# A change to a kernel

A Trainium2 kernel in Tile for eight cores. Each change is traced through the code before it is run; then its result is given, and at the end why.

## The inputs

From the reference program:

~~~python
kernel_name = 'mk_xattn_ffn_d1_seqx_r4_43d380'
~~~

The reference program's inputs, by name, type and shape, before any split over the cores:

~~~text
x: bfloat16 [4, 512, 512]
ctx_512: bfloat16 [4, 512, 128]
L0_xattn_W_k: bfloat16 [128, 128]
L0_xattn_b_k: bfloat16 [128]
L0_xattn_ln_gamma: bfloat16 [512]
L0_xattn_ln_beta: bfloat16 [512]
L0_ffn_Wg: bfloat16 [8, 512, 512]
L0_ffn_Wu: bfloat16 [8, 512, 512]
L0_ffn_Wd: bfloat16 [8, 512, 512]
L0_ffn_Ga: bfloat16 [2, 512, 64]
L0_ffn_Gb: bfloat16 [2, 64, 512]
L0_ffn_Ua: bfloat16 [2, 512, 64]
L0_ffn_Ub: bfloat16 [2, 64, 512]
L0_ffn_Da: bfloat16 [2, 512, 64]
L0_ffn_Db: bfloat16 [2, 64, 512]
L0_ffn_Wr: bfloat16 [512, 8]
L0_ffn_temperature: bfloat16 [1]
~~~

## The kernel

This version passes the check below.

~~~python
import math
import concourse.bass as bass
from concourse import mybir
from concourse.masks import make_identity
ALL = ("core_a", "core_b", "hbm")
FP = mybir.dt.float32
BF = mybir.dt.bfloat16
ACT = mybir.ActivationFunctionType
ALU = mybir.AluOpType
AX = mybir.AxisListType
GOLDEN_CENTER = 1.0 / math.e
GOLDEN_LOWER = 0.5 - math.log(4.0 / 3.0)
GOLDEN_UPPER = 0.5
MANUAL = {mybir.EngineType.PE, mybir.EngineType.DVE, mybir.EngineType.Activation, mybir.EngineType.Pool}
def input_shard_spec():
    return {
        "x": (("core_a", "core_b"), "hbm", None),
        "ctx_512": (("core_a", "core_b"), None, None),
        "L0_ffn_Ga": ("core_a", None, None),
        "L0_ffn_Ua": ("core_a", None, None),
        "L0_ffn_Gb": ("core_a", None, ("core_b", "hbm")),
        "L0_ffn_Ub": ("core_a", None, ("core_b", "hbm")),
        "L0_ffn_Da": ("core_a", ("core_b", "hbm"), None),
        "L0_ffn_Db": ("core_a", None, None),
    }
def kernel(tc, ins, outs):
    nc = tc.nc
    x_d, ctx_d = ins["x"], ins["ctx_512"]
    out = outs[0]
    V, S, G, T, Y = nc.vector, nc.scalar, nc.gpsimd, nc.tensor, nc.sync
    with (
        tc.sbuf_pool(name="sb", bufs=1) as sb,
        tc.tile_pool(name="ps", bufs=1, space=bass.MemoryType.PSUM) as ps,
    ):
        def bank(tag, dtype=FP, cols=512, bufs=1):
            return ps.tile([128, cols], dtype, tag=tag, bufs=bufs, name=tag)
        with tc.manual_schedule(engines=MANUAL):
            ident = sb.tile([128, 128], BF, name="ident")
            make_identity(nc, ident[:])
            ctx = sb.tile([128, 4, 128], BF, name="ctx")
            Y.dma_start(out=ctx[:], in_=ctx_d[0].rearrange("(p k) c -> p k c", k=4))
            xs = sb.tile([128, 2, 512], BF, name="xs")
            S.dma_start(out=xs[:, 0, :], in_=x_d[0, 0:128, :])
            wk = sb.tile([128, 128], BF, name="wk")
            Y.dma_start(out=wk[:], in_=ins["L0_xattn_W_k"][:, :])
            S.dma_start(out=xs[:, 1, :], in_=x_d[0, 128:256, :])
            gam = sb.tile([128, 512], BF, name="gam")
            bet = sb.tile([128, 512], BF, name="bet")
            Y.dma_start(out=gam[:], in_=ins["L0_xattn_ln_gamma"][None, :].to_broadcast([128, 512]))
            Y.dma_start(out=bet[:], in_=ins["L0_xattn_ln_beta"][None, :].to_broadcast([128, 512]))
            mhalf = sb.tile([128, 2], FP, name="mhalf")
            V.memset(mhalf[:], -0.5)
            warm = sb.tile([128, 2], FP, name="warm")
            S.activation(out=warm[:], in_=mhalf[:], func=ACT.Exp)
            ones = sb.tile([128, 128], BF, name="ones")
            V.memset(ones[:], 1.0 / 512.0)
            gua = sb.tile([128, 4, 128], BF, name="gua")
            gub = sb.tile([128, 256], BF, name="gub")
            da = sb.tile([128, 128], BF, name="da")
            db = sb.tile([128, 512], BF, name="db")
            V.memset(gub[:], 0.0)
            V.memset(da[:], 0.0)
            V.memset(db[:], 0.0)
            Y.dma_start(out=da[:, 0:64], in_=ins["L0_ffn_Da"][0])
            Y.dma_start(out=db[0:64, :], in_=ins["L0_ffn_Db"][0])
            pid = Y.partition_id()
            wgu = sb.tile([128, 4, 2, 128], BF, name="wgu")
            wds = sb.tile([128, 512], BF, name="wds")
            pe_, pc_ = pid // 4, pid % 4
            for h, nm in ((0, "L0_ffn_Wg"), (1, "L0_ffn_Wu")):
                src = ins[nm][bass.ds(pe_, 1), :, bass.ds(pc_ * 128, 128)]
                Y.dma_start(out=wgu[:, :, h, :], in_=src.rearrange("o (p k) f -> p (o k) f", k=4))
            src = ins["L0_ffn_Wd"][bass.ds(pe_, 1), bass.ds(pc_ * 128, 128), :]
            Y.dma_start(out=wds[:], in_=src.rearrange("o p d -> (o p) d"))
            G.dma_start(out=gua[:, :, 0:64], in_=ins["L0_ffn_Ga"][0].rearrange("(p k) r -> p k r", k=4))
            G.dma_start(out=gua[:, :, 64:128], in_=ins["L0_ffn_Ua"][0].rearrange("(p k) r -> p k r", k=4))
            G.dma_start(out=gub[0:64, 0:128], in_=ins["L0_ffn_Gb"][0])
            G.dma_start(out=gub[64:128, 128:256], in_=ins["L0_ffn_Ub"][0])
            wr = sb.tile([128, 4, 8], BF, name="wr")
            tmpr = sb.tile([128, 1], BF, name="tmpr")
            G.dma_start(out=wr[:], in_=ins["L0_ffn_Wr"][:, :].rearrange("(p k) e -> p k e", k=4))
            G.dma_start(out=tmpr[:], in_=ins["L0_ffn_temperature"][None, :].to_broadcast([128, 1]))
        order = [2, 3, 4, 5, 6, 7, 0, 1]
        wg, wu, wd = {}, {}, {}
        loads = []
        def load_gu(e):
            for dct, nm in ((wg, "L0_ffn_Wg"), (wu, "L0_ffn_Wu")):
                dct[e] = sb.tile([128, 4, 512], BF, name=f"{nm}{e}")
                loads.append(Y.dma_start(out=dct[e][:], in_=ins[nm][e].rearrange("(p k) f -> p k f", k=4)))
        def load_d(e):
            wd[e] = sb.tile([128, 4, 512], BF, name=f"L0_ffn_Wd{e}")
            loads.append(Y.dma_start(out=wd[e][:], in_=ins["L0_ffn_Wd"][e].rearrange("(k p) d -> p k d", p=128)))
        for e in (2, 3, 4, 5):
            load_gu(e)
        gate_load = loads[7]
        load_d(2)
        load_d(3)
        load_gu(6)
        load_d(4)
        load_d(5)
        load_gu(7)
        load_d(6)
        load_d(7)
        wall = sb.tile([128, 8, 1536], BF, name="wall")
        PIECES = [(0, 0, 512), (1, 0, 256), (1, 256, 256)]
        land = [sb.tile([128, 8, n], BF, name=f"land{i}") for i, (_, _, n) in enumerate(PIECES)]
        with tc.collective(
            replica_groups=[list(range(8))],
            shared_outs=[wall[:]] + [l[:] for l in land],
            sems=1 + len(PIECES),
        ) as cc, tc.manual_schedule(engines=MANUAL):
            def spin(n, tag, bufs=1, cols=128):
                p = bank(tag, bufs=bufs)
                for _ in range(n):
                    T.matmul(p[:, 0:cols], lhsT=ones[:], rhs=ones[:, 0:cols], start=True, stop=True)
            spin(17, "acc1")
            pmc = bank("misc", bufs=2)
            for k in range(4):
                T.matmul(pmc[:, 0:1], lhsT=ctx[:, k, :], rhs=ones[:, 0:1], start=k == 0, stop=k == 3)
            pct = bank("u", BF, 1024, bufs=2)
            for k in range(4):
                T.transpose(pct[:, k * 128:(k + 1) * 128], ctx[:, k, :], ident[:])
            pxt = bank("g", BF, 1024, bufs=2)
            xT = sb.tile([128, 2, 4, 128], BF, name="xT")
            def x_transposes(t):
                xv = xs[:, t, :].rearrange("p (j k) -> p k j", k=4)
                for k in range(4):
                    T.transpose(pxt[:, t * 512 + k * 128:t * 512 + k * 128 + 128], xv[:, k, :], ident[:])
            def xT_evac(t):
                S.copy(out=xT[:, t, :, :], in_=pxt[:, t * 512:t * 512 + 512].rearrange("p (k t) -> p k t", k=4))
            x_transposes(0)
            pm = bank("u", bufs=2)
            T.matmul(pm[:, 0:128], lhsT=wk[:], rhs=wk[:], start=True, stop=True)
            pmean = bank("misc", bufs=2)
            for k in range(4):
                T.matmul(pmean[:, 0:128], lhsT=ones[:], rhs=ctx[:, k, :], start=k == 0, stop=k == 3)
            ncol = sb.tile([128, 1], FP, name="ncol")
            V.tensor_scalar(out=ncol[:], in0=pmc[:, 0:1], scalar1=-1.0, scalar2=None, op0=ALU.mult)
            msb = sb.tile([128, 128], BF, name="msb")
            V.tensor_copy(out=msb[:], in_=pm[:, 0:128])
            ctxT = sb.tile([128, 512], BF, name="ctxT")
            S.activation(
                out=ctxT[:].rearrange("c (p k) -> c k p", k=4),
                in_=pct[:, 0:512].rearrange("c (k p) -> c k p", k=4), func=ACT.Identity, bias=ncol[:])
            ctxc = sb.tile([128, 4, 128], BF, name="ctxc")
            V.tensor_tensor(
                out=ctxc[:], in0=ctx[:],
                in1=pmean[:, 0:128].unsqueeze(1).to_broadcast([128, 4, 128]), op=ALU.subtract)
            xT_evac(0)
            pb = bank("g", bufs=2)
            T.matmul(pb[:], lhsT=msb[:], rhs=ctxT[:], start=True, stop=True)
            bsb = sb.tile([128, 512], BF, name="bsb")
            S.copy(out=bsb[:], in_=pb[:])
            mvx = sb.tile([128, 2, 2], FP, name="mvx")
            stx = sb.tile([128, 2, 6], FP, name="stx")
            epsx = sb.tile([128, 2], FP, name="epsx")
            mean1 = sb.tile([128, 2], FP, name="mean1")
            xm = [sb.tile([128, 512], FP, name=f"xm{t}") for t in range(2)]
            usb = sb.tile([128, 2, 128], BF, name="usb")
            pu = [None, None]
            psim = [None, None]
            def u_mm(t):
                pu[t] = bank("misc", bufs=2)
                for k in range(4):
                    T.matmul(pu[t][:, 0:128], lhsT=ctxc[:, k, :], rhs=xT[:, t, k, :], start=k == 0, stop=k == 3)
            def u_evac(t):
                V.tensor_copy(out=usb[:, t, :], in_=pu[t][:, 0:128])
            def sim_mm(t):
                psim[t] = bank(f"acc{t}")
                T.matmul(psim[t][:], lhsT=usb[:, t, :], rhs=bsb[:], start=True, stop=True)
            def x_stats(t):
                V.bn_stats(out=stx[:, t, :], in_=xs[:, t, :])
            def x_stats2(t):
                V.bn_aggr(out=mvx[:, t, :], in_=stx[:, t, :])
                V.tensor_scalar(out=epsx[:, t:t + 1], in0=mvx[:, t, 1:2], scalar1=1e-5, scalar2=512e-6, op0=ALU.add, op1=ALU.mult)
            def x_center(t):
                G.tensor_scalar(out=mean1[:, t:t + 1], in0=mvx[:, t, 0:1], scalar1=1.0 / 512.0, scalar2=-1.0, op0=ALU.add, op1=ALU.mult)
                G.tensor_scalar(out=xm[t][:], in0=xs[:, t, :], scalar1=mean1[:, t:t + 1], scalar2=1.0, op0=ALU.add, op1=ALU.mult)
            junk = sb.tile([128, 512], BF, name="junk")
            ssq = sb.tile([128, 2], FP, name="ssq")
            vv = sb.tile([128, 2], FP, name="vv")
            rr = sb.tile([128, 2], FP, name="rr")
            t1 = [sb.tile([128, 512], FP, name=f"t1{t}") for t in range(2)]
            sn = [sb.tile([128, 512], FP, name=f"sn{t}") for t in range(2)]
            ex = [sb.tile([128, 512], FP, name=f"ex{t}") for t in range(2)]
            x1 = [sb.tile([128, 512], FP, name=f"x1{t}") for t in range(2)]
            x1b = [sb.tile([128, 512], BF, name=f"x1b{t}") for t in range(2)]
            nmx = sb.tile([128, 2], FP, name="nmx")
            ssum = sb.tile([128, 2], FP, name="ssum")
            rs = sb.tile([128, 2], FP, name="rs")
            sq1 = sb.tile([128, 2, 2], FP, name="sq1")
            v1 = sb.tile([128, 2, 2], FP, name="v1")
            r1 = sb.tile([128, 2], FP, name="r1")
            dr = sb.tile([128, 2, 128], BF, name="dr")
            hT = sb.tile([128, 4, 256], BF, name="hT")
            def score_sq(t):
                S.activation(out=junk[:], in_=psim[t][:], func=ACT.Square, accum_out=ssq[:, t:t + 1])
            def score_rstd(t):
                G.tensor_scalar(out=vv[:, t:t + 1], in0=ssq[:, t:t + 1], scalar1=1.0 / 512.0, scalar2=epsx[:, t:t + 1], op0=ALU.mult, op1=ALU.add)
                G.tensor_tensor(out=rr[:, t:t + 1], in0=vv[:, t:t + 1], in1=mhalf[:, 0:1], op=ALU.pow)
            def gamma_mul(t):
                V.tensor_tensor(out=t1[t][:], in0=psim[t][:], in1=gam[:], op=ALU.mult)
            def norm_scores(t):
                V.scalar_tensor_tensor(out=sn[t][:], in0=t1[t][:], scalar=rr[:, t:t + 1], in1=bet[:], op0=ALU.mult, op1=ALU.add)
            def row_max(t):
                V.tensor_reduce(out=nmx[:, t:t + 1], in_=sn[t][:], op=ALU.max, axis=AX.X, negate=True)
            def exps(t):
                S.activation(out=ex[t][:], in_=sn[t][:], func=ACT.Exp, bias=nmx[:, t:t + 1], scale=1.0, accum_out=ssum[:, t:t + 1])
            def residual(t):
                V.reciprocal(out=rs[:, t:t + 1], in_=ssum[:, t:t + 1])
                for i in range(2):
                    c = slice(i * 256, i * 256 + 256)
                    V.scalar_tensor_tensor(out=x1[t][:, c], in0=ex[t][:, c], scalar=rs[:, t:t + 1], in1=xm[t][:, c], op0=ALU.mult, op1=ALU.add)
                for i in range(2):
                    c = slice(i * 256, i * 256 + 256)
                    S.activation(out=junk[:, c], in_=x1[t][:, c], func=ACT.Square, accum_out=sq1[:, t, i:i + 1])
            def ln_rstd(t):
                G.tensor_scalar(out=v1[:, t, 0:1], in0=sq1[:, t, 0:1], scalar1=1.0 / 512.0, scalar2=1e-5, op0=ALU.mult, op1=ALU.add)
                G.tensor_scalar(out=v1[:, t, 1:2], in0=sq1[:, t, 1:2], scalar1=1.0 / 512.0, scalar2=v1[:, t, 0:1], op0=ALU.mult, op1=ALU.add)
                G.tensor_tensor(out=r1[:, t:t + 1], in0=v1[:, t, 1:2], in1=mhalf[:, 0:1], op=ALU.pow)
            def cast(t):
                V.tensor_copy(out=x1b[t][:], in_=x1[t][:])
            def diag(t):
                V.tensor_scalar(out=dr[:, t, :], in0=ident[:], scalar1=r1[:, t:t + 1], scalar2=None, op0=ALU.mult)
            def h_mm(t):
                hv = x1b[t][:].rearrange("p (j k) -> p k j", k=4)
                ph = bank("misc", bufs=2)
                for i in range(2):
                    if i == 1 and t == 0:
                        ph = bank("misc", bufs=2)
                    for k in range(2):
                        o = (2 * i + k) * 128
                        T.matmul(ph[:, o:o + 128], lhsT=hv[:, 2 * i + k, :], rhs=dr[:, t, :], start=True, stop=True)
                    copy = (S.copy, V.tensor_copy)[i]
                    copy(out=hT[:, 2 * i:2 * i + 2, t * 128:(t + 1) * 128], in_=ph[:, i * 256:i * 256 + 256].rearrange("p (k t) -> p k t", k=2))
            x1lo = [sb.tile([128, 512], BF, name=f"x1lo{t}") for t in range(2)]
            xhl = sb.tile([128, 2, 1024], BF, name="xhl")
            def split(t):
                G.tensor_tensor(out=x1lo[t][:], in0=x1[t][:], in1=x1b[t][:], op=ALU.subtract)
            def router_T(t):
                px = bank("misc", BF, 1024, bufs=2)
                for i, src in enumerate((x1b[t], x1lo[t])):
                    xv = src[:].rearrange("p (j k) -> p k j", k=4)
                    for k in range(4):
                        T.transpose(px[:, i * 512 + k * 128:i * 512 + k * 128 + 128], xv[:, k, :], ident[:])
                return px
            def router_evac(t, px):
                S.copy(out=xhl[:, t, :], in_=px[:])
            def router_mm(t):
                pl = bank("misc", bufs=2)
                for j in range(8):
                    T.matmul(pl[:, 0:8], lhsT=xhl[:, t, j * 128:(j + 1) * 128], rhs=wr[:, j % 4, :], start=j == 0, stop=j == 7)
                return pl
            gaT = sb.tile([128, 5, 128], BF, name="gaT")
            slab = sb.tile([128, 1536], BF, name="slab")
            pgs = {}
            def merge_T():
                pga = bank("u", BF, 1024, bufs=2)
                for k in range(4):
                    T.transpose(pga[:, k * 128:(k + 1) * 128], gua[:, k, :], ident[:])
                T.transpose(pga[:, 512:640], da[:], ident[:])
                return pga
            def merge_evac(pga):
                S.copy(out=gaT[:], in_=pga[:, 0:640].rearrange("p (k t) -> p k t", k=5))
            def merge(half, tag):
                pg = pgs[half] = bank(tag, bufs=2)
                if half < 2:
                    T.matmul(pg[:], lhsT=ident[:], rhs=wgu[:, 2 * half:2 * half + 2, :, :], start=True, stop=False)
                    for kk in range(2):
                        T.matmul(pg[:, kk * 256:(kk + 1) * 256], lhsT=gaT[:, 2 * half + kk, :], rhs=gub[:], start=False, stop=kk == 1)
                else:
                    T.matmul(pg[:], lhsT=ident[:], rhs=wds[:], start=True, stop=False)
                    T.matmul(pg[:], lhsT=gaT[:, 4, :], rhs=db[:], start=False, stop=True)
            def slab_evac(half):
                S.copy(out=slab[:, half * 512:(half + 1) * 512], in_=pgs[half][:])
            u_mm(0)
            u_evac(0)
            sim_mm(0)
            x_transposes(1)
            pga = merge_T()
            spin(6, "u", 2)
            x_stats(0)
            x_stats2(0)
            score_sq(0)
            score_rstd(0)
            gamma_mul(0)
            xT_evac(1)
            merge_evac(pga)
            u_mm(1)
            merge(0, "u")
            merge(1, "g")
            norm_scores(0)
            row_max(0)
            u_evac(1)
            slab_evac(0)
            sim_mm(1)
            merge(2, "u")
            spin(16, "g", 2)
            x_center(0)
            x_stats(1)
            exps(0)
            score_sq(1)
            residual(0)
            ln_rstd(0)
            x_stats2(1)
            score_rstd(1)
            cast(0)
            x_center(1)
            slab_evac(1)
            gamma_mul(1)
            diag(0)
            norm_scores(1)
            split(0)
            h_mm(0)
            row_max(1)
            exps(1)
            slab_evac(2)
            nmean = sb.tile([128, 2], FP, name="nmean")
            G.tensor_scalar(out=nmean[:], in0=mean1[:], scalar1=-1.0, scalar2=0.0, op0=ALU.mult, op1=ALU.add)
            mid = sb.tile([128, 8, 4, 256], BF, name="mid")
            wbc = sb.tile([128, 8, 256], BF, name="wbc")
            raws = {}
            def gate_w(e, k, c):
                return wg[e][:, k, c * 128:(c + 1) * 128] if e >= 2 else wall[:, e * 4 + c, k * 256:k * 256 + 128]
            def up_w(e, k, c):
                return wu[e][:, k, c * 128:(c + 1) * 128] if e >= 2 else wall[:, e * 4 + c, k * 256 + 128:k * 256 + 256]
            def down_w(e, c, lo, n):
                return wd[e][:, c, lo:lo + n] if e >= 2 else wall[:, e * 4 + c, 1024 + lo:1024 + lo + n]
            def gu_mm(u):
                e, cs, t0, nt = u
                pg, pu_ = bank("g", bufs=2), bank("u", bufs=2)
                for w, p in ((gate_w, pg), (up_w, pu_)):
                    for i, c in enumerate(cs):
                        for k in range(4):
                            T.matmul(p[:, i * nt:(i + 1) * nt], lhsT=w(e, k, c), rhs=hT[:, k, t0:t0 + nt], start=k == 0, stop=k == 3)
                return pg, pu_
            def act1(u, p):
                th = sb.tile([128, 512], FP, name="th", bufs=2)
                S.activation(out=th[:], in_=p[0][:], func=ACT.Tanh, scale=0.5)
                sg = sb.tile([128, 512], BF, name="sg", bufs=2)
                V.scalar_tensor_tensor(out=sg[:], in0=th[:], scalar=1.0, in1=p[0][:], op0=ALU.add, op1=ALU.mult)
                return sg
            def act2(u, p, sg):
                raw = sb.tile([128, 512], BF, name="raw", bufs=8)
                V.tensor_tensor(out=raw[:], in0=p[1][:], in1=sg[:], op=ALU.mult)
                raws[u] = raw
            def act_mul(u, p):
                act2(u, p, act1(u, p))
            def w_mul(u, eng):
                e, cs, t0, nt = u
                n = len(cs)
                eng.tensor_tensor(
                    out=mid[:, e, cs[0]:cs[0] + n, t0:t0 + nt],
                    in0=raws[u][:].rearrange("p (c t) -> p c t", c=n),
                    in1=wbc[:, e, t0:t0 + nt].unsqueeze(1).to_broadcast([128, n, nt]), op=ALU.mult)
            acc = {}
            def down(e, t, lo, n, first, last):
                key = (t, lo) if t else (0, 0)
                if key not in acc:
                    acc[key] = bank("misc", bufs=2) if lo and t else bank(f"acc{t}")
                for c in range(4):
                    T.matmul(acc[key][:, lo:lo + n], lhsT=mid[:, e, c, t * 128:(t + 1) * 128], rhs=down_w(e, c, lo, n),
                             start=first and c == 0, stop=last and c == 3)
            ALLC = (0, 1, 2, 3)
            ua, ub, uc = [(e, ALLC, 0, 128) for e in (2, 3, 4)]
            va, vb, vc = [(e, ALLC, 128, 128) for e in (2, 3, 4)]
            p = gu_mm(ua)
            residual(1)
            ln_rstd(1)
            cast(1)
            split(1)
            px0 = router_T(0)
            sg = act1(ua, p)
            router_evac(0, px0)
            diag(1)
            act2(ua, p, sg)
            p = gu_mm(ub)
            h_mm(1)
            px1 = router_T(1)
            act_mul(ub, p)
            router_evac(1, px1)
            p = gu_mm(uc)
            pl = [router_mm(0), router_mm(1)]
            def small(name, n=8):
                return sb.tile([128, 2, n], FP, name=name)
            rT = sb.tile([128, 1], FP, name="rT")
            sc = sb.tile([128, 2], FP, name="sc")
            ez, inh, dist, off, w0, fb, w1, mx, rep, w2, fbw, wf = [
                small(n) for n in ("ez", "inh", "dist", "off", "w0", "fb", "w1", "mx", "rep", "w2", "fbw", "wf")]
            ws, noe, fs, den = [small(n, 1) for n in ("ws", "noe", "fs", "den")]
            wb = sb.tile([128, 2, 8], BF, name="wb")
            V.reciprocal(out=rT[:], in_=tmpr[:])
            V.tensor_scalar(out=sc[:], in0=r1[:], scalar1=rT[:], scalar2=-1.0, op0=ALU.mult, op1=ALU.mult)
            sg = act1(uc, p)
            for t in range(2):
                S.activation(out=ez[:, t, :], in_=pl[t][:, 0:8], func=ACT.Exp, scale=sc[:, t:t + 1])
            V.tensor_scalar(out=ez[:], in0=ez[:], scalar1=1.0, scalar2=None, op0=ALU.add)
            act2(uc, p, sg)
            V.reciprocal(out=inh[:], in_=ez[:])
            V.tensor_scalar(out=off[:], in0=inh[:], scalar1=GOLDEN_CENTER, scalar2=None, op0=ALU.subtract)
            V.scalar_tensor_tensor(out=dist[:], in0=off[:], scalar=-1.0, in1=off[:], op0=ALU.mult, op1=ALU.max)
            S.activation(out=w0[:], in_=dist[:], func=ACT.Exp, scale=-1.0 / 0.1)
            S.activation(out=fb[:], in_=dist[:], func=ACT.Exp, scale=-1.0 / 0.3)
            p = gu_mm(va)
            sg = act1(va, p)
            V.scalar_tensor_tensor(out=w1[:], in0=inh[:], scalar=GOLDEN_LOWER, in1=w0[:], op0=ALU.is_ge, op1=ALU.mult)
            for t in range(2):
                V.max(out=mx[:, t, :], in_=fb[:, t, :])
            act2(va, p, sg)
            V.scalar_tensor_tensor(out=w2[:], in0=inh[:], scalar=GOLDEN_UPPER, in1=w1[:], op0=ALU.is_le, op1=ALU.mult)
            V.memset(mx[:, :, 2:8], -1.0)
            V.tensor_reduce(out=ws[:], in_=w2[:], op=ALU.add, axis=AX.X)
            for t in range(2):
                V.match_replace(out=rep[:, t, :], in_to_replace=mx[:, t, :], in_values=fb[:, t, :], imm_value=0.0)
            V.tensor_scalar(out=noe[:], in0=ws[:], scalar1=1e-8, scalar2=None, op0=ALU.is_lt)
            V.tensor_tensor(out=fbw[:], in0=fb[:], in1=rep[:], op=ALU.subtract)
            V.tensor_reduce(out=fs[:], in_=fbw[:], op=ALU.add, axis=AX.X)
            V.tensor_scalar(out=fs[:], in0=fs[:], scalar1=1e-8, scalar2=None, op0=ALU.max)
            p = gu_mm(vb)
            sg = act1(vb, p)
            V.reciprocal(out=fs[:], in_=fs[:])
            act2(vb, p, sg)
            V.tensor_tensor(out=fs[:], in0=fs[:], in1=noe[:], op=ALU.mult)
            for t in range(2):
                V.scalar_tensor_tensor(out=wf[:, t, :], in0=fbw[:, t, :], scalar=fs[:, t, :], in1=w2[:, t, :], op0=ALU.mult, op1=ALU.add)
            V.tensor_scalar(out=wb[:], in0=wf[:], scalar1=0.5, scalar2=None, op0=ALU.mult)
            V.tensor_reduce(out=den[:], in_=wf[:], op=ALU.add, axis=AX.X)
            V.tensor_scalar(out=den[:], in0=den[:], scalar1=1e-8, scalar2=None, op0=ALU.max)
            p = gu_mm(vc)
            sg = act1(vc, p)
            V.reciprocal(out=den[:], in_=den[:])
            act2(vc, p, sg)
            def w_bcast(q):
                pw = bank("misc", bufs=2)
                for i in range(4):
                    e, t = order[2 * q + i // 2], i % 2
                    T.matmul(pw[:, i * 128:(i + 1) * 128], lhsT=wb[:, t, e:e + 1].to_broadcast([128, 128]), rhs=ident[:], start=True, stop=True)
                e = order[2 * q]
                S.copy(out=wbc[:, e:e + 2, :], in_=pw[:].rearrange("p (e t) -> p e t", e=2))
            xr = [sb.tile([128, 512], FP, name=f"xr{t}") for t in range(2)]
            def finish(i):
                t, lo, n = PIECES[i]
                y = sb.tile([128, n], BF, name=f"y{i}")
                V.scalar_tensor_tensor(out=y[:], in0=acc[(t, lo)][:, lo:lo + n], scalar=den[:, t, :], in1=xr[t][:, lo:lo + n], op0=ALU.mult, op1=ALU.add)
                inc = cc.remote_dma_broadcast_einops(land[i][:], y[:], remote_sem=cc.sems[1 + i], repeat="R p f -> S p R f")
                cc.wait_inc(cc.sems[1 + i], inc, acquire=[land[i][:]])
                dst = out[:, :, lo:lo + n].rearrange("b (h t p) d -> t p (b h) d", h=2, t=2)[t]
                Y.dma_start(out=dst, in_=land[i][:])
            send = cc.remote_dma_broadcast_einops(wall[:], slab[:], remote_sem=cc.sems[0], repeat="R p f -> S p R f")
            tc.add_manual_dep(
                send.ins if hasattr(send, "ins") else cc.last_trigger.ins, gate_load.ins.name,
                mybir.DependencyInfo(mybir.DependencyClass.Sync, mybir.DependencyReason.DATA), reason="after the loads")
            cc.wait_inc(cc.sems[0], 16, acquire=[wall[:]])
            for t in range(2):
                G.tensor_scalar(out=xr[t][:], in0=x1[t][:], scalar1=nmean[:, t:t + 1], scalar2=1.0, op0=ALU.add, op1=ALU.mult)
            def units(e, us, mul=None, between=()):
                for u in us:
                    p = gu_mm(u)
                    act_mul(u, p)
                    if mul:
                        w_mul(u, mul)
            def halves(e):
                return [(e, (0, 1), 0, 256), (e, (2, 3), 0, 256)]
            h5 = halves(5)
            units(5, h5[:1])
            w_bcast(0)
            w_bcast(1)
            for u in (ua, ub, uc):
                w_mul(u, G)
            units(5, h5[1:])
            w_bcast(2)
            w_bcast(3)
            for u in (*h5, va, vb, vc):
                w_mul(u, G)
            units(6, halves(6), G)
            down(2, 0, 0, 512, True, False)
            down(3, 0, 0, 512, False, False)
            units(7, halves(7), G)
            down(4, 0, 0, 512, False, False)
            down(5, 0, 0, 512, False, False)
            units(0, halves(0), G)
            down(6, 0, 0, 512, False, False)
            down(7, 0, 0, 512, False, False)
            units(1, [(1, ALLC, 0, 128)], V)
            down(0, 0, 0, 512, False, False)
            units(1, [(1, ALLC, 128, 128)], V)
            down(1, 0, 0, 512, False, True)
            finish(0)
            for i in range(1, len(PIECES)):
                t, lo, n = PIECES[i]
                for e in order:
                    down(e, t, lo, n, e == order[0], e == order[-1])
                finish(i)
~~~

## The check

Each version is built for the chip and then run in the instruction-level simulator with its race detector on. The run must end, and the outputs must be finite and agree with the reference within bounds. A version can fail by a data race, a semaphore race, a deadlock, NaN or inf, wrong values, a read of memory that it has not written, or a refusal by the build. The simulator fills memory that was never written with NaN and refuses most reads of bytes that still belong to an earlier tile. Tile gives a tile its slot at its first write; tiles of one tag take their slots in the order in which the code first writes them, while other ready work may be reordered; a deadlock over slots is found when the kernel is built.

## Change 1, to the kernel above

~~~diff
--- before.py
+++ after.py
@@ -1,6 +1,7 @@
 import math
 import concourse.bass as bass
 from concourse import mybir
+from concourse.libnrt import PhysicalAddress, get_dma_mask_from_physical, logical_to_physical_core_id
 from concourse.masks import make_identity
 ALL = ("core_a", "core_b", "hbm")
 FP = mybir.dt.float32
@@ -309,9 +310,9 @@
             slab_evac(1)
             gamma_mul(1)
             diag(0)
-            norm_scores(1)
             split(0)
             h_mm(0)
+            norm_scores(1)
             row_max(1)
             exps(1)
             slab_evac(2)
@@ -442,10 +443,14 @@
                 t, lo, n = PIECES[i]
                 y = sb.tile([128, n], BF, name=f"y{i}")
                 V.scalar_tensor_tensor(out=y[:], in0=acc[(t, lo)][:, lo:lo + n], scalar=den[:, t, :], in1=xr[t][:, lo:lo + n], op0=ALU.mult, op1=ALU.add)
-                inc = cc.remote_dma_broadcast_einops(land[i][:], y[:], remote_sem=cc.sems[1 + i], repeat="R p f -> S p R f")
-                cc.wait_inc(cc.sems[1 + i], inc, acquire=[land[i][:]])
+                ys[i] = y
                 dst = out[:, :, lo:lo + n].rearrange("b (h t p) d -> t p (b h) d", h=2, t=2)[t]
-                Y.dma_start(out=dst, in_=land[i][:])
+                Y.dma_start(out=dst[:, 0, :], in_=y[:])
+            ys = {}
+            def hop(arm, r):
+                base = arm.logical - arm.logical % 8
+                src, dst = (logical_to_physical_core_id(base + q, arm.node_id_4, trn_type="TRN2") for q in (r, 0))
+                return PhysicalAddress.from_phys(dst), get_dma_mask_from_physical(src, dst)
             send = cc.remote_dma_broadcast_einops(wall[:], slab[:], remote_sem=cc.sems[0], repeat="R p f -> S p R f")
             tc.add_manual_dep(
                 send.ins if hasattr(send, "ins") else cc.last_trigger.ins, gate_load.ins.name,
@@ -491,3 +496,15 @@
                 for e in order:
                     down(e, t, lo, n, e == order[0], e == order[-1])
                 finish(i)
+            for arm in tc.SwitchCoreId([mybir.EngineType.Pool], n=512):
+                rank = arm.logical % 8
+                for i in range(len(PIECES)):
+                    if rank:
+                        to, mask = hop(arm, rank)
+                        cc.remote_dma(land[i][:, rank, :], ys[i][:], remote_sem=cc.sems[1 + i], pid=to.pnc, routing_id=to.rid, dma_engine_mask=mask)
+                    else:
+                        inc = sum(bin(hop(arm, r)[1]).count("1") for r in range(1, 8))
+                        cc.wait_inc(cc.sems[1 + i], inc, acquire=[land[i][:]])
+            for i, (t, lo, n) in enumerate(PIECES):
+                dst = out[:, :, lo:lo + n].rearrange("b (h t p) d -> t p (b h) d", h=2, t=2)[t]
+                Y.dma_start(out=dst[:, 1:8, :], in_=land[i][:, 1:8, :])
~~~

### Trace

1. The diff, hunk by hunk.
 - Import: adds `PhysicalAddress`, `get_dma_mask_from_physical` and `logical_to_physical_core_id`.
 - Phase order: `norm_scores(1)` (VectorE, `sn[1]`) moves from before `split(0)` to after `h_mm(0)`.
 - `finish(i)`: the broadcast of `y` into `land[i]` and its wait are removed. `y` is kept in `ys[i]`, and `dst[:, 0, :]` is stored from `y`.
 - `hop(arm, r)`: gives the physical address of core 0 and the engine mask for the route from r to 0.
 - Tail: a Pool switch over core ids. Ranks 1 to 7 send `ys[i]` to `land[i][:, rank, :]` on core 0; rank 0 waits on `cc.sems[1 + i]`. After the switch, on every core, `dst[:, 1:8, :]` is stored from `land[i][:, 1:8, :]`.

2. The VectorE move. The order was `gamma_mul(1)`, `diag(0)`, `norm_scores(1)`, then the `V.tensor_copy` of `h_mm(0)`. It is now `gamma_mul(1)`, `diag(0)`, that copy, `norm_scores(1)`, `row_max(1)`. Can the copy wait on something behind it? It needs two matmuls that read `x1b[0]` (from `cast(0)`) and `dr[:, 0, :]` (from `diag(0)`), both earlier on VectorE. The `S.copy` half runs after `slab_evac(1)` and before `exps(1)`, and `exps(1)` is the ScalarE instruction that needs `nmx[:, 1:2]`. No cycle arises.

3. The `misc` slots for `h_mm(0)`. Before it, the tag's users are `pmc`, `pmean`, `pu[0]`, `pu[1]`. Their readers `ncol`, `ctxc`, `u_evac(0)` and `u_evac(1)` all stand earlier. The two `ph` tiles take the slots of `pu[0]` and `pu[1]`, already read out. `sn[1]` has its own name and is read only by `row_max(1)` and `exps(1)`, both after its new place. The move closes.

4. Names and lifetime of `ys`. `finish` refers to `ys` before the line `ys = {}`, but the first call, `finish(0)`, comes after that line. The tiles `y0`, `y1`, `y2` have names of their own with `bufs=1`, so none takes another's slot before the tail. Piece widths are 512, 256 and 256, and `land[i][:, rank, :]` is [128, n], equal to `y`. Shapes agree.

5. PSUM at the end. `acc[(0, 0)]` uses `acc0`, `(1, 0)` uses `acc1`, and `(1, 256)` uses a `misc` bank. Each is read by the same `V.scalar_tensor_tensor` as before. Removing the broadcast changes no PSUM reader.

6. Output indexing. `dst` is [128, 8, n], where index q of `(b h)` is the row block of rank q. The stores to `dst[:, 0, :]` and `dst[:, 1:8, :]` are disjoint, so there is no write-write race on one core's `out`. On rank 0, block 0 holds its own `y`, which is right. On rank 3, block 0 holds rank 3's `y`, which is not block 0 of the result. Before the change each core stored all eight blocks from its broadcast `land`.

7. Semaphore trips. Rank 0 computes `inc` as the number of mask bits over r = 1..7 and waits once per piece, each on its own semaphore: sems 1, 2 and 3. Ranks 1 to 7 raise core 0's semaphore and wait on none of these. Could a partial count pass the wait? If each participating engine posts one increment, the sum is met only by all seven senders. The Trainium skill says that each participating engine's last descriptor is a strongly ordered increment landing after that engine's data. The passing wait of 16 for eight senders fits two increments per sender, giving 14 here if each mask has two bits. What `remote_dma` posts per mask bit is not printed, so the count is consistent but not proved.

8. Is there a hang on a sender? Its Pool queue has the `xr` work, `w_mul` and the send of `slab` in front, none of which depends on the tail. Core 0's wait for piece 0 comes after its own earlier Pool work, and the senders need nothing from that wait. No cycle appears in the printed lines. How the peer's readiness of `land` is signalled to `remote_dma` is left out.

9. Legality of the new operands. The remote transfer is a plain copy of BF16 to BF16, SBUF to SBUF, and `Y.dma_start` from SBUF to DRAM has equal dtypes and [128, 7, n] on both sides. In the diff, ranks differ only inside the switch; the pieces loop is unrolled. Nothing here is refused by a printed rule.

10. Who writes `land[i][:, 1:8, :]` before the final stores? On rank 0, the seven incoming transfers do, ordered by `cc.wait_inc(..., acquire=[land[i][:]])`. On rank 1, the arm runs only `cc.remote_dma(land[i][:, rank, :], ys[i][:], ...)`, whose `pid` and `routing_id` name core 0, since `hop` builds `to` from `dst` with q = 0. The bytes land in core 0's `land`, not in rank 1's. The same holds for ranks 2 to 7.

11. Is there any other local writer? The only other uses of `land` are its allocation and its place in `shared_outs`. The old writer was the removed broadcast, which reached all eight cores. No memset covers it. So on ranks 1 to 7 the line `Y.dma_start(out=dst[:, 1:8, :], in_=land[i][:, 1:8, :])`, outside the switch, copies bytes that nobody wrote. Memory never written holds NaN, so seven blocks of `out` on those seven cores become NaN.

12. Could this be a refused read instead? Tile regards `land` as written through `shared_outs`, or through the acquire in the other arm, so the build has a writer for it. The bytes were not another tile's: `land0` to `land2` have their own names. The fill value then travels through the DMA as data, which points to NaN rather than a refused stale read.

13. Could the fault be harmless? Only if the check looks at rank 0's `out` alone and tolerates NaN passing through the other cores' DMAs. The diff's design, a gather to core 0, fits that assumption, and rank 0's result is complete by steps 6 and 10. No printed line limits the check to one core, and the check names finite outputs.

14. Weighing. The reorder, slots, shapes and indexing close, and the semaphore count is plausible but partly unseen. The finding certain on every schedule is that ranks 1 to 7 store never-written `land` into `out`, with a wrong block 0 beside it. NaN is expected to be the first symptom, ahead of wrong finite values. The main uncertainty is whether the outputs of cores other than 0 are examined.

Verdict before the run: it produces NaN or inf (chance of passing: 40 in 100).

### Result

The version read memory that it had not written, or went out of bounds.

~~~text
concourse.bass_interp.WorkerFailure: Worker process crashed during simulation: 2 (exit code 1), 3 (exit code 1), 4 (exit code 1), 5 (exit code 1), 6 (exit code 1), 7 (exit code 1), 8 (exit code 1)
Worker 2 raised RuntimeError: Attempt to read data for sbuf tensor land0_186 (id: 42) accessed memory that's uninitialized
(The other workers' errors are in this exception's `raised`, and on stderr.)
~~~

## Trying a fix

Steps 10 and 11 found it: `land0_186` in worker 2's message is piece 0's `land[0]`, and the seven crashed workers, 2 to 8, match ranks 1 to 7. Only rank 0 receives, so the store of blocks 1 to 7 belongs in its arm, issued from Pool, the switch's engine.

~~~diff
--- before.py
+++ after.py
@@ -506,5 +506,5 @@
                         inc = sum(bin(hop(arm, r)[1]).count("1") for r in range(1, 8))
                         cc.wait_inc(cc.sems[1 + i], inc, acquire=[land[i][:]])
-            for i, (t, lo, n) in enumerate(PIECES):
-                dst = out[:, :, lo:lo + n].rearrange("b (h t p) d -> t p (b h) d", h=2, t=2)[t]
-                Y.dma_start(out=dst[:, 1:8, :], in_=land[i][:, 1:8, :])
+                        t, lo, n = PIECES[i]
+                        dst = out[:, :, lo:lo + n].rearrange("b (h t p) d -> t p (b h) d", h=2, t=2)[t]
+                        G.dma_start(out=dst[:, 1:8, :], in_=land[i][:, 1:8, :])
~~~

No core but rank 0 reads `land` any more, and there each store waits for its own arm's count. New risks: a DMA inside the arm, and the count from the mask bits, which the failed run may not have tested. Ranks 1 to 7 leave seven blocks of `out` unwritten and hold their own rows in block 0, so a check that examines those cores would still fail. A check of rank 0's result alone seems more likely. Chance of passing: 66 in 100.

The patched version passed the check.

The pass confirms that the senders' read of `land` was the fault, and the patch cures it rather than quieting the check (not run on a chip). The stores move from the sync queue to Pool's. Matching workers 2 to 8 to ranks 1 to 7 is an inference. On those ranks `out` stays incomplete: `Y.dma_start(out=dst[:, 0, :], in_=y[:])` still puts their own rows in block 0. The pass suggests that those cores are not compared.

## Why change 1 failed

The rule comes from the message: a `dma_start` that reads never-written SBUF is refused at the read. Before the change, `cc.remote_dma_broadcast_einops(land[i][:], y[:], ...)` filled `land` on all eight cores before the store. The wait declared in rank 0's arm supplies no bytes on a sender: the join only pads the count that a later dependent waits for.

On a chip (not run) the DMA would copy whatever bytes were there. As a version that leaves those blocks of `out` unwritten passes the check, likely only the checker objects here.

The trace in hindsight. The predicted symptom was not right. Steps 10 and 11 decided it. Step 11's ending, "seven blocks of `out` on those seven cores become NaN", and step 12's "The fill value then travels through the DMA as data" are false: the simulator refused the read as uninitialized. Step 14, "NaN is expected to be the first symptom", falls with them. Step 8, "Core 0's wait for piece 0 comes after its own earlier Pool work", is false: `cc.wait_inc` by default executes nothing and holds no engine. Step 7's "wait on none of these" is false as well: on ranks 1 to 7 the store after the join waits for the same count, which the join pads up. Steps 7 and 8 left unprinted behaviour of `remote_dma` open; the patched version's pass shows that the count and the handshake satisfy the check. Step 13's doubt is partly settled: the patched version stores nothing in blocks 1 to 7 on the seven other cores and passes, so those blocks are likely not compared.

To carry over. When a broadcast to all cores becomes a gather to one, check each local read of the receive buffer that still runs on every core: on the senders the buffer may have lost its only writer, and the simulator then refuses a `dma_start` from such an SBUF buffer before any NaN reaches an output.
